# A change to a kernel

A Trainium2 kernel in raw Bass. Each change is traced through the code before it is run; then its result is given, and at the end why.

## The inputs

The reference program's inputs, by name, type and shape:

~~~text
x: float32 [64, 32, 256]
itok_B_0_7: int32 [64]
fside_8xS_0: float32 [8, 32]
itok_B_0_15: int32 [64]
L0_cond_weights: float32 [8, 32, 32]
L0_ffn_U: float32 [8, 256, 64]
L0_ffn_V: float32 [8, 64, 256]
L0_ffn_W1: float32 [256, 256]
L0_ffn_b1: float32 [256]
L0_ffn_W2: float32 [256, 8]
L0_ffn_b2: float32 [8]
L1_cond_W: float32 [16, 256, 256]
L1_cond_b: float32 [16, 256]
L1_ffn_gate_w: float32 [64, 256]
L1_ffn_w_gate: float32 [64, 176, 256]
L1_ffn_w_up: float32 [64, 176, 256]
L1_ffn_w_down: float32 [64, 256, 176]
L1_ffn_sh_gate: float32 [352, 256]
L1_ffn_sh_up: float32 [352, 256]
L1_ffn_sh_down: float32 [256, 352]
~~~

## The kernel

This version passes the check below. Parts that the changes do not touch are left out, as marked.

~~~python
from contextlib import ExitStack
import concourse.bass as bass
from concourse import mybir
F32 = mybir.dt.float32
BF16 = mybir.dt.bfloat16
I32 = mybir.dt.int32
U32 = mybir.dt.uint32
ALU = mybir.AluOpType
ACT = mybir.ActivationFunctionType
AX = mybir.AxisListType
P = 128
B, S, D = 64, 32, 256
N = B * S
NS0, NS1 = 8, 16
K0, R0 = 8, 64
E, TOPK, F, FS = 64, 6, 176, 352
CAP = 2 * ((N * TOPK + E - 1) // E)
DC = D // P
G = 4
GT = N // G
TG = GT // P
TT = N // P
BG = B // G
BT = P // S
KR = K0 * R0
KC = KR // P
TJ = CAP // P
H = P // 2
SPACED = CAP + H
SLOTS = E * SPACED
RW = 272
TOK, WGT, EID = D, D + 1, D + 1 + TOPK
QP = 32
K3 = 3 * QP
SR = 8
UN = 8
FR, FT = P, F - P
CU = 64
WROW = DC * (FR + CU + FT + FR) + D
SCH = [(0, P), (P, P), (2 * P, FS - 2 * P)]
UE = 4
NW = 16
UL = 8
E1 = E + UL
WIDTHS4 = [160, 216, 280, CAP]
WIDTHS5 = [144, 184, 248, 312, CAP]
USED, UNUSED, LANDED = range(3)
READ = 4
assert TJ * P == CAP and G * GT == N
def program(nc, x, xT, idq0, idb0, idb1, w0, fs0, W1, b1, W2, b2, VT, UT, cW, cb, gT, wblk, wdt, sgu, sd, out):
    ctx = ExitStack()
    with ctx:
        def sb(name, shape, dt=F32):
            return ctx.enter_context(nc.sbuf_tensor(name, shape, dt))
        def sem(name):
            return ctx.enter_context(nc.semaphore(name))
        slots_d = nc.dram_tensor("slot_rows", [E1 * SPACED, RW], F32).ap()
        acc = [nc.dram_tensor(f"acc{j}", [N, D], F32).ap() for j in range(2)]
        ident = sb("ident", [P, P])
        identb = sb("identb", [P, P], BF16)
        tri = sb("tri", [P, P], BF16)
        onesb = sb("onesb", [P, P], BF16)
        sel = sb("sel", [3 * K0, KR], BF16)
        iota64 = sb("iota64", [P, E])
        e_off = sb("e_off", [P, E1])
        pcol = sb("pcol", [P, 1])
        iota_i = sb("iota_i", [P, E], I32)
        e_off_i = sb("e_off_i", [P, E1], I32)
        pcol_i = sb("pcol_i", [P, 1], I32)
        tokid = sb("tokid", [P, TT], I32)
        zrow = sb("zrow", [P, D])
        blank = sb("blank", [H, RW])
        i_q0 = sb("i_q0", [P, TT], I32)
        f_q0 = sb("f_q0", [P, TT])
        i_b0 = sb("i_b0", [K3, B], I32)
        i_b1 = sb("i_b1", [K3, B], I32)
        f_b0 = sb("f_b0", [K3, B])
        f_b1 = sb("f_b1", [K3, B])
# ... lines 79 to 125 left out
        OH = sb("OH", [P, TOPK, TG * E])
        M = sb("M", [P, TG * E], BF16)
        mc = sb("mc", [P, TG + 1, E], BF16)
        sa = sb("sa", [P, TG * E])
        sc = sb("sc", [P, TG * E])
        slf = sb("slf", [P, TOPK, TG])
        sli = sb("sli", [P, 2, TOPK, TG], I32)
        sil = sb("sil", [P, len(SCH), GT])
        hs = sb("hs", [P, len(SCH), GT])
        wall = hs[:, 0, 0:NS0 * S].rearrange("p (n s) -> p n s", s=S)
        gath0 = sil[:, 0, 0:TT * S].rearrange("p (t s) -> p t s", s=S)
        wb2 = sb("wb2", [P, 2, WROW])
        wt4 = sb("wt4", [P, UE, D])
        wt_more = sb("wt_more", [P, 3, D])
        facts = sb("facts", [P, 3, E1], I32)
        unused = sb("unused", [P, E1])
        tiles_f = sb("tiles_f", [P, E])
        seen = sb("seen", [P, E])
        fl = sb("fl", [P, E])
        onesf = sb("onesf", [P, E])
        last_wait = sb("last_wait", [P, 2], I32)
        sids = sb("sids", [P, SR, TJ], I32)
        wcol = sb("wcol", [P, SR, TJ])
        wk = sb("wk", [P, TJ, TOPK])
        cw_flat = cw[:, :, :, :].rearrange("p s k n -> p (s k n)")
        xg = cw_flat[:, 0:UE * TJ * RW].rearrange("p (u j d) -> p u j d", j=TJ, d=RW)
        xgT2 = sb("xgT2", [P, 2, DC, CAP])
        xgT = [xgT2[:, 0, :, :], xgT2[:, 1, :, :]] + [t[:, 0:DC * CAP].rearrange("p (k n) -> p k n", n=CAP) for t in (
            x_g[:, :, :].rearrange("p t d -> p (t d)"), xT_g[:, :, :].rearrange("p k n -> p (k n)"))]
        sg = sb("sg", [P, 2, CAP])
        ones_and_sums = xgT2[:, :, :, :].rearrange("p a k n -> p (a k n)").bitcast(BF16)
        OHb = ones_and_sums[:, 0:TOPK * TG * E].rearrange("p (k n) -> p k n", n=TG * E)
        OHt = ones_and_sums[:, TOPK * TG * E:(TOPK + 3) * TG * E].rearrange("p (k n) -> p k n", n=TG * E)
        hh = sb("hh", [P, 2, 2, CAP])
        yo = [t[:, b * TJ * D:(b + 1) * TJ * D].rearrange("p (j d) -> p j d", d=D)
              for t in (sil[:, :, :].rearrange("p c n -> p (c n)"), OH[:, :, :].rearrange("p k n -> p (k n)")) for b in range(2)]
        yin = [cw_flat[:, h * TT * D:(h + 1) * TT * D].rearrange("p (t d) -> p t d", d=D) for h in (1, 0)]
        assert UE * TJ * RW <= TT * D
# ... lines 164 to 167 left out
        wt_later = [W1s[:, 0, :], W1s[:, 1, :]] + [t[:, :, :].rearrange("p t e -> p (t e)") for t in (Ls, Lm)] + [sa[:, :], sc[:, :], wt_more[:, 0, :], wt_more[:, 1, :]]
        wt_later += [past_rows[:, 4 * WROW + i * D:4 * WROW + (i + 1) * D] for i in range(3)] + [wt_more[:, 2, :]]
        wt = [wt4[:, i, :] for i in range(UE)] + wt_later
        bank = [ctx.enter_context(nc.psum_tensor(f"bank{i}", [P, 512], F32)) for i in range(8)]
        bankb = bank[1][:, :].bitcast(BF16)
        COND = [6, 7, 2, 3]
        GUB = [0, 2, 4]
        SDB = [(7, 6), (7, 0)]
        def gcol(b, k, lo, n):
            o = k * (FR + CU + FT + FR) + lo
            return wb[b][:, o:o + n]
        def g_first(b, k): return gcol(b, k, 0, FR)
        def rest(b, k): return gcol(b, k, FR, CU + FT)
        def u_first(b, k): return gcol(b, k, FR + CU + FT, FR)
        def down_first(b): return wb[b][:, WROW - D:WROW]
        s_tick = sem("tick")
        s_const = sem("consts_made")
# ... lines 185 to 194 left out
        s_hp = sem("hidden_in_psum")
# ... lines 196 to 214 left out
        s_cp = sem("cond_rows_in_psum")
# ... lines 216 to 227 left out
        s_pair = sem("slots_ready")
# ... lines 229 to 235 left out
        s_flags = sem("flags_ready")
# ... lines 237 to 241 left out
        s_xg = [sem(f"expert_rows_loaded{i}") for i in range(UE)]
# ... lines 243 to 254 left out
        s_wz2 = sem("later_short_weights_padded")
        s_fin = sem("output_ready")
        s_out = sem("output_stored")
        def by_pieces(eng, used, work, done):
            with eng.If(used > P):
                work(0, P)
                with eng.If(used > P + H):
                    work(1, P)
                    with eng.If(used > 2 * P):
                        with eng.If(used > 2 * P + H):
                            work(2, P)
                        with eng.Else():
                            work(2, H)
                    with eng.Else():
                        eng.sem_inc(done or s_tick, 16)
                with eng.Else():
                    work(1, H)
                    eng.sem_inc(done or s_tick, 16)
            with eng.Else():
                with eng.If(used > H):
                    work(0, P)
                with eng.Else():
                    work(0, H)
                eng.sem_inc(done or s_tick, 32)
        def notes(eng):
            known = {}
            def get(what, e, u):
                lead = u % READ
                if (what, u - lead) not in known:
                    for old in [k for k in known if k[0] == what and k[1] < u - 3 * READ]:
                        del known[old]
                    known[what, u - lead] = nc.values_load_multi_w_load_instructions(
                        facts[0:1, what, bass.ds(e - lead, READ)], engines=[eng.engine],
                        skip_runtime_bounds_check_because="a count of rows clamped to 1 to CAP, or a row number clamped to the table by the minimum with CAP")[1]
                return known[what, u - lead][lead]
            return get
        def all_steps(step):
            for e in range(E):
                step(e, e, first=e == 0)
        def in_rounds(eng, step):
            with eng.Fori(0, E // UL) as i:
                for u in range(UL):
                    step(i * UL + u, u)
        def weights(eng, e, b):
            eng.dma_start(wb[b], wblk[bass.ds(e, 1), :, :].rearrange("a p n -> p (a n)")).then_inc(s_wb[b], 16)
            eng.dma_start(wt[b][0:FT], wdt[bass.ds(e, 1), :, :].rearrange("a p n -> p (a n)")).then_inc(s_wb[b], 16)
        block = ctx.enter_context(nc.Block())
        LAND0 = 6
        @block.sync
        def _(sp):
            sp.sem_inc(s_xp, 2 * UE)
            sp.sem_inc(s_ids2, 2 * UE)
            sp.dma_start(i_q0[:, :], idq0).then_inc(s_ids, 16)
            sp.dma_start(i_b0[:, :], idb0.to_broadcast([K3, B])).then_inc(s_ids, 16)
# ... lines 309 to 322 left out
            def cond_weights(g, t):
                for q in range(BT):
                    m = t * BT + q
                    which = sp.value_load(i_b1[0:1, g * BG + m:g * BG + m + 1], min_val=0, max_val=NS1 - 1)
                    sp.dma_start(cw[:, m, :, :], cW[bass.ds(which, 1), :, :].rearrange("a (k p) n -> p (a k) n", p=P)).then_inc(s_cw[t], 16)
            sp.wait_ge(s_ids, 48)
            for t in range(TG):
# ... lines 330 to 333 left out
            for g in range(G - 1):
                sp.wait_ge(s_mix, 2 * g + 2)
                sp.dma_start(x_g[:, :, :], x[(g + 1) * GT:(g + 2) * GT, :].rearrange("(t p) d -> p t d", p=P)).then_inc(s_x, 16)
                sp.wait_ge(s_x1, 2 * g + 2)
                sp.dma_start(xT_g[:, :, :], xT[:, (g + 1) * GT:(g + 2) * GT].rearrange("(k p) n -> p k n", p=P)).then_inc(s_xT, 16)
                for t in range(TG):
                    sp.wait_ge(s_cp, TG * g + t + 1)
                    cond_weights(g + 1, t)
            sp.wait_ge(s_wz, 1)
            weights(sp, 0, 0)
            weights(sp, 1, 1)
            sp.wait_ge(s_up, DC * G)
            weights(sp, 2, 2)
            weights(sp, 3, 3)
            sp.wait_ge(s_const, 3)
            sp.wait_ge(s_flags, 2)
            get = notes(sp)
            def fill(e, u):
                sp.dma_start(slots_d[bass.ds(get(UNUSED, e, u), H), :], blank[:, :]).then_inc(s_unused[u % UN], 16)
            for e in range(UL):
                fill(e, e)
            sp.wait_ge(s_wz2, 1)
            sp.wait_ge(s_mix, DC * G)
            sp.wait_ge(s_cp, TG * G)
            sp.wait_ge(s_x1p, 2 * G)
            for e in range(UE, NW):
                weights(sp, e, e)
            for g in range(G):
                sp.wait_ge(s_scat[g], 16 * TOPK * TG)
            def loads(e, u):
                def load(j, rows):
                    sp.dma_start(xg[0:rows, u % UE, j, :], slots_d[bass.ds(e * SPACED + j * P, rows), :]).then_inc(s_xg[u % UE], 16)
                used = get(USED, e, u)
                sp.wait_ge(s_unused[u % UN], (16 // UN) * (e - u % UN + UN))
                sp.sem_inc(s_tick, 1)
                by_pieces(sp, used, load, s_xg[u % UE])
            def step(e, u):
                sp.wait_ge(s_xp, 2 * e + 2)
                sp.wait_ge(s_ids2, 2 * e + 2)
                sp.sem_inc(s_tick, 1)
                loads(e, u)
                fill(e + UL, u + UL)
            in_rounds(sp, step)
            for j in range(2):
                sp.wait_ge(s_land, LAND0 + E + 1 + j)
# ... lines 379 to 386 left out
        def _(pool):
# ... lines 388 to 404 left out
            pool.affine_select(out=selv, in_=selv, compare_op=ALU.is_ge, fill=0.0, base=0,
                               pattern=[[-3, K0], [0, R0]], channel_multiplier=1)
            pool.iota(blank[:, TOK:TOK + 1].bitcast(I32), [[0, 1]], base=N, channel_multiplier=1).then_inc(s_const, 1)
            pool.wait_ge(s_const, 3)
            pool.affine_select(out=selv, in_=selv, compare_op=ALU.is_ge, fill=0.0, base=2,
# ... lines 410 to 415 left out
            pool.wait_ge(s_x1, 2)
            pool.wait_ge(s_const, 5)
            for j in range(2):
                pool.dma_start(acc[j].rearrange("(p r) d -> p r d", p=P),
                               zrow[:, :].unsqueeze(1).to_broadcast([P, N // P, D])).then_inc(s_acc[j], 16)
            for g in range(G):
                pool.wait_ge(s_pair, 2 * (g + 1))
                for t in range(TG):
                    for k in range(TOPK):
                        pool.indirect_dma_start(slots_d, bass.IndirectOffsetOnAxis(sli[:, g % 2, k, t:t + 1], 0),
                                                ctok[:, g % 2, t, :], None, bounds_check=SLOTS - 1, oob_is_err=False)\
                            .then_inc(s_scat[g], 16)
            pool.wait_ge(s_flags, 3)
            get = notes(pool)
            def scatters(e, u):
                def scatter(j, rows):
                    if j == 1:
                        pool.wait_ge(s_ys, 2 * e + 3)
                        pool.sem_inc(s_tick, 1)
                    if j == 2:
                        pool.wait_ge(s_yv, e + 2)
                        pool.sem_inc(s_tick, 1)
                    pool.indirect_dma_start(acc[u % 2], bass.IndirectOffsetOnAxis(sids[0:rows, u % SR, j:j + 1], 0),
                                            yo[u % UE][0:rows, j, :], None, bounds_check=N - 1, oob_is_err=False, compute_op=ALU.add).then_inc(s_acc[u % 2], 16)
                used, landed = get(USED, e, u), pool.value_load(facts[0:1, LANDED, bass.ds(e, 1)], min_val=16, max_val=16 * (TJ * E + TJ))
                pool.wait_ge(s_acc[u % 2], landed)
                pool.sem_inc(s_land, 1)
                pool.wait_ge(s_ys, 2 * e + 2)
                pool.sem_inc(s_tick, 1)
                by_pieces(pool, used, scatter, None)
            def step(e, u):
                scatters(e, u)
# ... lines 448 to 453 left out
        def _(act):
            act.sem_inc(s_ys, 1)
            def mixed(g):
                act.wait_ge(s_mix, 2 * g + 1)
                act.activation(h0T[:, 0, :], bank[0][:, :], ACT.Copy).then_inc(s_h0, 1)
            def base_rows(g):
                for h in range(2):
                    act.wait_ge(s_x1p, 2 * g + h + 1)
                    act.activation(base[:, g * TG + 2 * h:g * TG + 2 * h + 2, :],
                                   bank[4 + h][:, :].rearrange("p (t d) -> p t d", d=D), ACT.Copy).then_inc(s_base, 1)
            def hidden(g):
                for c in range(DC):
                    act.wait_ge(s_hp, 2 * g + 1 + c)
                    act.activation(hT[:, c, :], bank[2 + c][:, :], ACT.Relu, bias=b1s[:, c:c + 1]).then_inc(s_h, 1)
            def group(g):
# ... lines 469 to 477 left out
                if g >= 2:
                    act.wait_ge(s_scat[g - 2], 16 * TOPK * TG)
                for t in (0, 2):
                    act.wait_ge(s_cp, TG * g + t + 1)
                    act.activation(ctok[:, g % 2, t, 0:D], bank[COND[t]][:, 0:D], ACT.Copy).then_inc(s_cta, 1)
                act.wait_ge(s_cTp, 2 * g + 1)
# ... lines 484 to 492 left out
            def tokens(e, u):
                act.wait_ge(s_xp, 2 * (e + UE) + 1)
                act.activation(xgT[u % UE][:, 0, :], bank[0][:, 0:CAP], ACT.Copy).then_inc(s_xs, 1)
            mixed(0)
            hidden(0)
            for g in range(G):
                group(g)
            for g in range(G):
                for c, (lo, n) in enumerate(SCH):
                    if g == G - 1 and c == 2:
                        tokens(0, 0)
                    act.wait_ge(s_sh, len(SCH) * g + c + 1)
                    if g:
                        act.wait_ge(s_hs, len(SCH) * (g - 1) + c + 1)
                    act.activation(sil[0:n, c, :], bank[GUB[c]][0:n, :], ACT.Silu).then_inc(s_sil, 1)
                    if g == 0 and c == 1:
                        base_rows(G - 1)
            def step(e, u, first=False):
                if not first:
                    act.wait_ge(s_hh, 2 * e)
                act.wait_ge(s_gu, 3 * e + 1)
                act.activation(sg[:, 0, :], bank[2][:, 0:CAP], ACT.Silu).then_inc(s_sg, 1)
                act.wait_ge(s_gu, 3 * e + 2)
                act.activation(sg[0:FT, 1, :], bank[4][0:FT, 0:CAP], ACT.Silu).then_inc(s_sg, 1)
                if not first:
                    rows_out(e - 1, u - 1)
                if not (isinstance(e, int) and e >= E - 2):
                    tokens(e + 2, u + 2)
                if not first and e - 1 < E - NW:
                    weights(act, e - 1 + NW, (u - 1) % NW)
            def rows_out(e, u):
                act.wait_ge(s_ids2, 2 * (e + UE) + 2)
                act.wait_ge(s_land, LAND0 + e - 1)
                for j in range(2):
                    act.wait_ge(s_dp, 2 * e + 1 + j)
                    act.activation(yo[u % UE][:, j, :], bank[5 + j][:, 0:D], ACT.Copy, scale=wcol[:, u % SR, j:j + 1]).then_inc(s_ys, 1)
            tokens(1, 1)
            all_steps(step)
            rows_out(E - 1, E - 1)
        @block.vector
        def _(dve):
            v = nc.vector
            links = [0]
            def link(ins):
                links[0] += 1
                ins.then_inc(s_v, 1)
                dve.wait_ge(s_v, links[0])
            def mixed(g):
                dve.wait_ge(s_mix, 2 * g + 2)
                v.tensor_copy(h0T[:, 1, :], bank[1][:, :]).then_inc(s_h0, 1)
            dve.sem_inc(s_yv, 1)
            v.memset(mc[:, :, :], 0.0)
            v.memset(unused[:, :], 0.0)
            v.memset(ctok[:, :, :, EID + TOPK:RW], 0.0)
            v.memset(gath0[:, :, :], 0.0)
            v.memset(fs3[:, :], 0.0)
# ... lines 549 to 565 left out
            def mixing(lo, hi):
                for n in range(NS0):
                    link(v.copy_predicated(gath0[:, lo:hi, :], maskq[:, n, lo:hi].unsqueeze(2).to_broadcast([P, hi - lo, S]),
                                           wall[:, n, :].unsqueeze(1).to_broadcast([P, hi - lo, S])))
                for q in range(BT):
                    last = v.tensor_copy(bd[q * S:(q + 1) * S, lo:hi, q * S:(q + 1) * S], gath0[q * S:(q + 1) * S, lo:hi, :])
                last.then_inc(s_dve0, 1)
            def biases(lo, hi):
                v.tensor_tensor(bias0[:, lo:hi, :], f_b0[:, lo:hi].unsqueeze(2).to_broadcast([K3, hi - lo, S]),
                                fs3[:, :].unsqueeze(1).to_broadcast([K3, hi - lo, S]), ALU.mult).then_inc(s_bias0, 1)
            dve.wait_ge(s_wall, 16 * (BT + 1))
            mixing(0, TG)
# ... lines 578 to 586 left out
            def cond_bias():
                dve.wait_ge(s_w, 16 * 8)
                link(v.tensor_copy(cb3[0:NS1, :], cbs[:, :]))
                link(v.tensor_tensor(cbr[:, :], cbs[:, :], cb3[0:NS1, :], ALU.subtract))
                link(v.tensor_copy(cb3[QP:QP + NS1, :], cbr[:, :]))
                link(v.tensor_copy(cbs[:, :], cb3[QP:QP + NS1, :]))
                link(v.tensor_tensor(cbr[:, :], cbr[:, :], cbs[:, :], ALU.subtract))
                v.tensor_copy(cb3[2 * QP:2 * QP + NS1, :], cbr[:, :]).then_inc(s_cb3, 1)
            def shared_hidden(g, c):
                n = SCH[c][1]
                dve.wait_ge(s_sil, len(SCH) * g + c + 1)
                v.tensor_tensor(hs[0:n, c, :], sil[0:n, c, :], bank[GUB[c] + 1][0:n, :], ALU.mult).then_inc(s_hs, 1)
            def shared_add(g, halves=range(2)):
                for h in halves:
                    dve.wait_ge(s_sdp, 2 * g + h + 1)
                    rows2 = base[:, g * TG + 2 * h:g * TG + 2 * h + 2, :]
                    v.tensor_tensor(rows2, rows2, bank[SDB[g == G - 1][h]][:, :].rearrange("p (t d) -> p t d", d=D), ALU.add).then_inc(s_sb, 1)
            def slots_begun():
                link(v.tensor_tensor(sc[:, :], sc[:, :], sa[:, :], ALU.add))
                link(v.tensor_tensor(OH[:, :, :], OHb[:, :, :], sc[:, :].unsqueeze(1).to_broadcast([P, TOPK, TG * E]), ALU.mult))
            def slots_summed(g):
                link(v.reduce_sum(slf[:, :, :], OH[:, :, :].rearrange("p k (t e) -> p k t e", e=E), AX.X))
                v.tensor_copy(sli[:, g % 2, :, :], slf[:, :, :]).then_inc(s_pair, 1)
            def choice_weights(g):
                dve.wait_ge(s_m8e, 2 * g + 2)
                link(v.reduce_sum(zs[:, :], Lm[:, :, :], AX.X))
                link(v.reciprocal(zs[:, :], zs[:, :]))
                link(v.tensor_tensor(v8m[:, :, :], v8m[:, :, :], zs[:, :].unsqueeze(2).to_broadcast([P, TG, 8]), ALU.mult))
                link(v.reduce_sum(s6[:, :], v8m[:, :, 0:TOPK], AX.X))
                link(v.tensor_scalar(s6[:, :], s6[:, :], 1e-20, None, ALU.add))
                link(v.reciprocal(s6[:, :], s6[:, :]))
                v.tensor_copy(ctok[:, g % 2, :, EID:EID + TOPK], i8f[:, :, 0:TOPK])
                v.tensor_tensor(ctok[:, g % 2, :, WGT:WGT + TOPK], v8m[:, :, 0:TOPK],
                                s6[:, :].unsqueeze(2).to_broadcast([P, TG, TOPK]), ALU.mult).then_inc(s_pair, 1)
            def group(g):
                last_group = g == G - 1
# ... lines 623 to 641 left out
                for c in range(KC):
                    if g and c == 2:
                        slots_summed(g - 1)
                    elif c == 2:
                        v.tensor_scalar(ohb[:, :, :], f_b1[:, :].unsqueeze(2).to_broadcast([K3, B, S]), pm[:, 0:1], None, ALU.is_equal).then_inc(s_cb3, 1)
                    dve.wait_ge(s_vx, KC * g + c + 1)
                    dve.wait_ge(s_spr, KC * g + c + 1)
                    v.tensor_tensor(z[:, c, :], spread[:, c % 2, :], bank[4 + c][:, :], ALU.mult).then_inc(s_z, 1)
                if g == 0:
                    biases(BG, B)
                dve.wait_ge(s_xT, 16 * g + 16)
                for c in range(DC):
                    dve.wait_ge(s_up, DC * g + c + 1)
                    v.tensor_tensor(x1T[:, c, :], xT_g[:, c, :], bank[c][:, :], ALU.add).then_inc(s_x1, 1)
                if g >= 2:
                    dve.wait_ge(s_scat[g - 2], 16 * TOPK * TG)
                for t in (1, 3):
                    dve.wait_ge(s_cp, TG * g + t + 1)
                    v.tensor_copy(ctok[:, g % 2, t, 0:D], bank[COND[t]][:, 0:D]).then_inc(s_ctv, 1)
                v.tensor_copy(ctok[:, g % 2, :, TOK].bitcast(I32), tokid[:, g * TG:(g + 1) * TG])
# ... lines 662 to 695 left out
                dve.wait_ge(s_rk, g + 1)
                v.tensor_scalar(sa[:, :], bank[6][:, TG * E:2 * TG * E], float(CAP), float(SLOTS), ALU.is_ge, ALU.mult)
                v.tensor_tensor(sc[:, :].rearrange("p (t e) -> p t e", e=E), bank[6][:, TG * E:2 * TG * E].rearrange("p (t e) -> p t e", e=E),
                                e_off[:, 0:E].unsqueeze(1).to_broadcast([P, TG, E]), ALU.add).then_inc(s_rkr, 1)
                if last_group:
                    last = v.tensor_scalar(unused[:, 0:E], bank[6][:, 0:E], float(CAP), None, ALU.min)
                    last.then_inc(s_fl, 1)
                dve.wait_ge(s_rkr, g + 1)
                if last_group:
                    slots_begun()
                    slots_summed(g)
                    shared_hidden(0, 1)
                    shared_hidden(0, 2)
                    choice_weights(g)
            for g in range(G):
                group(g)
            steps = [1]
            def flink(ins):
                steps[0] += 1
                ins.then_inc(s_fl, 1)
                dve.wait_ge(s_fl, steps[0])
            dve.wait_ge(s_fl, 1)
            v.tensor_scalar(facts[:, USED, 0:E], unused[:, 0:E], 1.0, None, ALU.max).then_inc(s_flags, 1)
            v.tensor_tensor(facts[:, UNUSED, :], unused[:, :], e_off[:, :], ALU.add).then_inc(s_flags, 1)
            v.tensor_scalar(fl[:, :], unused[:, 0:E], P + 0.5, None, ALU.is_ge)
            flink(v.tensor_scalar(tiles_f[:, :], unused[:, 0:E], 2 * P + 0.5, None, ALU.is_ge))
            flink(v.tensor_tensor(tiles_f[:, :], tiles_f[:, :], fl[:, :], ALU.add))
            flink(v.tensor_scalar(tiles_f[:, :], tiles_f[:, :], 1.0, None, ALU.add))
            for u in range(2):
                last = v.tensor_tensor_scan(seen[:, u:E:2], onesf[:, 0:E:2], tiles_f[:, u:E:2], 0.0, ALU.mult, ALU.add)
            flink(last)
            flink(v.tensor_tensor(fl[:, :], seen[:, :], tiles_f[:, :], ALU.subtract))
            v.tensor_scalar(facts[:, LANDED, 0:E], fl[:, :], 16.0, 16.0, ALU.mult, ALU.add)
            v.tensor_scalar(last_wait[:, :], seen[:, E - 2:E], 16.0, 16.0, ALU.mult, ALU.add).then_inc(s_flags, 1)
            dve.wait_ge(s_hp, DC * G)
            dve.wait_ge(s_cp, TG * G)
            dve.wait_ge(s_pair, 2 * G)
            for t in wt_later:
                last = v.memset(t, 0.0)
            last.then_inc(s_wz2, 1)
            dve.wait_ge(s_base, 2 * G)
            shared_add(0)
            def tokens(e, u):
                dve.wait_ge(s_xp, 2 * (e + UE) + 2)
                v.tensor_copy(xgT[u % UE][:, 1, :], bank[1][:, 0:CAP]).then_inc(s_xv, 1)
            for g in range(1, G):
                for c in range(len(SCH)):
                    if g == G - 1 and c == 2:
                        tokens(0, 0)
                    shared_hidden(g, c)
                if g < G - 1:
                    shared_add(g)
            def slots(e, u):
                if not (isinstance(e, int) and e < SR):
                    dve.wait_ge(s_land, LAND0 + e - 6)
                    dve.sem_inc(s_tick, 1)
                v.tensor_copy(sids[:, u % SR, :], xg[:, u % UE, :, TOK].bitcast(I32)).then_inc(s_ids2, 1)
                if u:
                    dve.wait_ge(s_ids2, 2 * (e + UE) + 1)
                    dve.sem_inc(s_tick, 1)
                v.scalar_tensor_tensor(wk[:, :, :], xg[:, u % UE, :, EID:EID + TOPK], iota64[:, bass.ds(e, 1)],
                                       xg[:, u % UE, :, WGT:WGT + TOPK], ALU.is_equal, ALU.mult).then_inc(s_wk, 1)
                dve.wait_ge(s_wk, e + 1)
                dve.sem_inc(s_tick, 1)
                v.reduce_sum(wcol[:, u % SR, :], wk[:, :, :], AX.X).then_inc(s_ids2, 1)
            def rows_out(e, u):
                dve.wait_ge(s_ids2, 2 * (e + UE) + 2)
                dve.wait_ge(s_land, LAND0 + e - 1)
                dve.wait_ge(s_dp, 2 * e + 2)
                v.tensor_scalar(yo[u % UE][:, 2, :], bank[7][:, 0:D], wcol[:, u % SR, 2:3], None, ALU.mult).then_inc(s_yv, 1)
            def step(e, u, first=False):
                dve.wait_ge(s_gu, 3 * e + 2)
                dve.wait_ge(s_sg, 2 * e + 2)
                v.tensor_tensor(hh[0:FT, u % 2, 1, :], sg[0:FT, 1, :], bank[4][CU:CU + FT, 0:CAP], ALU.mult).then_inc(s_hh, 1)
                dve.wait_ge(s_gu, 3 * e + 3)
                v.tensor_tensor(hh[:, u % 2, 0, :], sg[:, 0, :], bank[3][:, 0:CAP], ALU.mult).then_inc(s_hh, 1)
                if not first:
                    rows_out(e - 1, u - 1)
# ... lines 774 to 785 left out
            for j in range(2):
                for q in range(G):
# ... lines 788 to 792 left out
                    part = base[:, q * TG:(q + 1) * TG, :]
                    v.tensor_tensor(part, part, yin[j][:, q * TG:(q + 1) * TG, :], ALU.add).then_inc(s_fin if j else s_cv, 1)
        @block.tensor
        def _(pe):
# ... lines 797 to 799 left out
            def vx_part(o, c):
                return mm(bank[4 + o][:, :], VTs[:, c, o * P:(o + 1) * P], h0T[:, c, :], start=c == 0, stop=c == DC - 1)
            def vx(o):
                vx_part(o, 0)
                vx_part(o, 1).then_inc(s_vx, 1)
            def mix(g):
                pe.wait_ge(s_x, 16 * g + 16)
                for c in range(DC):
                    for t in range(TG):
                        mm(bank[c][:, t * P:(t + 1) * P], x_g[:, t, c * P:(c + 1) * P], bd[:, g * TG + t, :], start=t == 0, stop=False)
                    if g == 0:
                        pe.wait_ge(s_bias0, 1)
                    mm(bank[c][:, :], onesb[0:K3, :], bias0[:, g * BG:(g + 1) * BG, :].rearrange("p b s -> p (b s)"),
                       start=False, stop=True).then_inc(s_mix, 1)
            def base_rows(g):
                for h in range(2):
                    for c in range(DC):
                        for t in (2 * h, 2 * h + 1):
                            last = tr(bank[4 + h][:, (t % 2) * D + c * P:(t % 2) * D + (c + 1) * P], x1T[:, c, t * P:(t + 1) * P], ident[:, :])
                    last.then_inc(s_x1p, 1)
            def layer1(g):
                if g == 0:
                    pe.wait_ge(s_w, 16 * 8)
                pe.wait_ge(s_h0, 2 * g + 2)
                for o in range(DC):
                    for c in range(DC):
                        last = mm(bank[2 + o][:, :], W1s[:, c, o * P:(o + 1) * P], h0T[:, c, :], start=c == 0, stop=c == DC - 1)
                    last.then_inc(s_hp, 1)
                if g:
                    pe.wait_ge(s_base, 2 * g)
                vx(0)
            def group(g):
# ... lines 832 to 848 left out
                def spread_alpha(c):
                    if c >= 2:
                        pe.wait_ge(s_spr, KC * g + c - 1)
                    mm(bank[2 + c % 2][:, :], sel[:, c * P:(c + 1) * P], alT[:, :], start=True, stop=True).then_inc(s_sp, 1)
# ... lines 853 to 865 left out
                def cond(tiles):
# ... lines 867 to 870 left out
                    for c in range(DC):
                        pe.wait_ge(s_x1, 2 * g + c + 1)
                        for t in tiles:
# ... lines 874 to 877 left out
                            if c == DC - 1:
                                last.then_inc(s_cp, 1)
                def condT(t):
                    pe.wait_ge(s_ctv if t % 2 else s_cta, 2 * g + t // 2 + 1)
                    for c in range(DC):
                        last = tr(bank[t // 2][:, c * 2 * P + (t % 2) * P:c * 2 * P + (t % 2 + 1) * P], ctok[:, g % 2, t, c * P:(c + 1) * P], ident[:, :])
                    if t % 2:
                        last.then_inc(s_cTp, 1)
                def router(t):
                    pe.wait_ge(s_cTv if t >= 2 else s_cTa, g + 1)
                    for c in range(DC):
                        last = mm(bank[6][:, t * E:(t + 1) * E], cTs[:, g, c, t * P:(t + 1) * P], gTs[:, c, :], start=c == 0, stop=c == DC - 1)
                    if t == TG - 1:
                        last.then_inc(s_rp, 1)
# ... lines 892 to 921 left out
            def shared_chunk(g, s_):
                lo, n = SCH[s_]
                if g == 0:
                    if s_ == 0:
                        pe.wait_ge(s_ws, 16 * (1 + len(SCH)))
                    if s_ == 2:
                        pe.wait_ge(s_base, 2 * G)
                else:
                    pe.wait_ge(s_hs, len(SCH) * (g - 1) + s_ + 1)
                for a in range(2):
                    for c in range(DC):
                        last = mm(bank[GUB[s_] + a][0:n, :], sgus[:, c, a, lo:lo + n], cTs[:, g, c, :],
                                  start=c == 0, stop=c == DC - 1)
                last.then_inc(s_sh, 1)
            def shared_down(g, tiles):
                for t in tiles:
                    if t == 0:
                        pe.wait_ge(s_hs, len(SCH) * (g + 1))
                    if t % 2 == 0 and g and (g < G - 1 or t == 0):
                        pe.wait_ge(s_sb, 2 * (g - 1) + t // 2 + 1)
                    if t == 2 and g == 0:
                        pe.wait_ge(s_fl, 1)
                    for s_, (lo, n) in enumerate(SCH):
                        last = mm(bank[SDB[g == G - 1][t // 2]][:, (t % 2) * D:(t % 2 + 1) * D], hs[0:n, s_, t * P:(t + 1) * P], sds[0:n, s_, :],
                                  start=s_ == 0, stop=s_ == len(SCH) - 1)
                    if t % 2:
                        last.then_inc(s_sdp, 1)
# ... lines 949 to 953 left out
            shared_chunk(1, 0)
            shared_down(0, range(TG))
            get = notes(pe)
            def tokens(e, u):
                def turn(c, j):
                    return tr(bank[c][:, j * P:(j + 1) * P], xg[:, u % UE, j, c * P:(c + 1) * P], ident[:, :])
                used = get(USED, e, u)
                pe.wait_ge(s_xg[u % UE], (16 * TJ // UE) * (e - u % UE + UE))
                if u:
                    pe.wait_ge(s_xs, e)
                    pe.wait_ge(s_xv, e)
                pe.sem_inc(s_tick, 1)
                with pe.If(used > 2 * P):
                    for c in range(DC):
                        turn(c, 2)
                with pe.Else():
                    pe.sem_inc(s_tick, 1)
                for c in range(DC):
                    turn(c, 0)
                    turn(c, 1).then_inc(s_xp, 1)
            def step(e, u, first=False):
                b = u % NW
                used = get(USED, e, u)
                pe.wait_ge(s_wb[b], 32 * (e // NW + 1))
                if isinstance(e, int) and e == E - 1:
                    pe.wait_ge(s_xs, e + 1)
                    pe.wait_ge(s_xv, e + 1)
                if not first:
                    pe.wait_ge(s_sg, 2 * e - 1)
                pe.sem_inc(s_tick, 1)
                def gate_up(n):
                    for o, w, m in ((2, g_first, FR), (4, rest, CU + FT), (3, u_first, FR)):
                        if not first and o != 2:
                            pe.wait_ge(s_hh, 2 * e - 1 if o == 4 else 2 * e)
                        for c in range(DC):
                            ins = mm(bank[o][0:m, 0:n], w(b, c), xgT[u % UE][:, c, 0:n], start=c == 0, stop=c == DC - 1)
                        ins.then_inc(s_gu, 1)
                def by_widths(widths):
                    if len(widths) == 1:
                        gate_up(widths[0])
                        return
                    mid = len(widths) // 2
                    with pe.If(used > widths[mid - 1]):
                        by_widths(widths[mid:])
                    with pe.Else():
                        by_widths(widths[:mid])
                by_widths(WIDTHS5 if u % 16 < 9 and u > 1 else WIDTHS4)
                if not first:
                    down(e - 1, u - 1)
                if not (isinstance(e, int) and e >= E - 2):
                    tokens(e + 2, u + 2)
                if first:
                    shared_down(G - 1, [0, 1])
            def down(e, u):
                def tile(j):
                    o = bank[5 + j][:, 0:D]
                    mm(o, hh[:, u % 2, 0, j * P:(j + 1) * P], down_first(u % NW), start=True, stop=False)
                    return mm(o, hh[:, u % 2, 1, j * P:(j + 1) * P], wt[u % NW], start=False, stop=True)
                used = get(USED, e, u)
                if u == E - 1:
                    pe.wait_ge(s_hh, 2 * e + 2)
                if isinstance(e, int) and e == 0:
                    pe.wait_ge(s_sb, 2 * (G - 1) + 1)
                pe.wait_ge(s_ys, 2 * e + 1)
                pe.wait_ge(s_yv, e + 1)
                pe.sem_inc(s_tick, 1)
                with pe.If(used > P):
                    tile(0).then_inc(s_dp, 1)
                    with pe.If(used > 2 * P):
                        tile(2)
                    with pe.Else():
                        pe.sem_inc(s_tick, 1)
                    tile(1).then_inc(s_dp, 1)
                with pe.Else():
                    tile(0).then_inc(s_dp, 2)
            for g in range(1, G):
                shared_chunk(g, 1)
                if g == G - 1:
                    pe.wait_ge(s_flags, 2)
                    pe.wait_ge(s_hs, len(SCH) * g + 1)
                    pe.sem_inc(s_tick, 1)
                    tokens(0, 0)
                shared_chunk(g, 2)
                if g < G - 1:
                    shared_chunk(g + 1, 0)
                    shared_down(g, range(TG))
            tokens(1, 1)
            pe.wait_ge(s_hs, len(SCH) * G)
            pe.wait_ge(s_sb, 2 * (G - 1))
            all_steps(step)
            shared_down(G - 1, [2])
            down(E - 1, E - 1)
            shared_down(G - 1, [3])
IN = ["x", "xT", "idq0", "idb0", "idb1", "w0", "fs0", "W1", "b1", "W2", "b2", "VT", "UT", "cW", "cb", "gT", "wblk", "wdt", "sgu", "sd"]
def kernel(x, itok_B_0_7, fside_8xS_0, itok_B_0_15, L0_cond_weights, L0_ffn_U, L0_ffn_V, L0_ffn_W1, L0_ffn_b1,
# ... lines 1049 to 1055 left out
    def packed(w_gate, w_up, w_down):
        g = np.asarray(w_gate).transpose(0, 2, 1).reshape(E, DC, P, F).transpose(0, 2, 1, 3)
        u = np.asarray(w_up).transpose(0, 2, 1).reshape(E, DC, P, F).transpose(0, 2, 1, 3)
        gap = np.zeros((E, P, DC, CU - FT), g.dtype)
        gu = np.concatenate([g, gap, u[..., FR:], u[..., :FR]], axis=3).reshape(E, P, WROW - D)
        d = np.asarray(w_down).transpose(0, 2, 1)
        return np.concatenate([gu, d[:, :FR]], axis=2), d[:, FR:]
# ... lines 1063 to 1079 left out
    for name in IN:
        a = np.ascontiguousarray(arrays[name])
        arrays[name] = a
        aps.append(nc.dram_tensor(f"in_{name}", a.shape, mybir.dt.from_np(a.dtype), kind="ExternalInput").ap())
    out = nc.dram_tensor("out_y", (N, D), F32, kind="ExternalOutput").ap()
# ... lines 1085 to 1088 left out
~~~

## The check

Each version is built for the chip and then run in the instruction-level simulator with its race detector on. The run must end, and the outputs must be finite and agree with the reference within bounds. A version can fail by a data race, a semaphore race, a deadlock, NaN or inf, wrong values, a read of memory that it has not written, or a refusal by the build. The simulator fills memory that was never written with NaN and refuses most reads of bytes that still belong to an earlier tile.

## Change 1, to the kernel above

~~~diff
--- before.py
+++ after.py
@@ -42,9 +42,25 @@
 NW = 16
 UL = 8
 E1 = E + UL
-WIDTHS4 = [160, 216, 280, CAP]
-WIDTHS5 = [144, 184, 248, 312, CAP]
-USED, UNUSED, LANDED = range(3)
+KEY = 256
+HIGH = KEY * 512
+FREE = E - UE
+def rank_of(e):
+    if e == E - 1:
+        return FREE - 1
+    k = (e - UE) // 2
+    return FREE - 2 - k if e % 2 else k
+def most_rows(e):
+    return CAP if e < UE else min(CAP, N * TOPK // (rank_of(e) + 1))
+def widths(e):
+    if e < UE:
+        return [144, 184, 248, 312, CAP]
+    p = (FREE - rank_of(e) - 0.5) / FREE
+    mean = N * TOPK / E
+    usual = mean + mean / 3 * (p ** 0.135 - (1 - p) ** 0.135) / 0.1975
+    top = most_rows(e)
+    return sorted({min(top, max(H, round((usual + more) / 8) * 8)) for more in (-8, 8, 32)} | {top})
+USED, UNUSED, LANDED, EXPERT = range(4)
 READ = 4
 assert TJ * P == CAP and G * GT == N
 def program(nc, x, xT, idq0, idb0, idb1, w0, fs0, W1, b1, W2, b2, VT, UT, cW, cb, gT, wblk, wdt, sgu, sd, out):
@@ -55,6 +71,7 @@
         def sem(name):
             return ctx.enter_context(nc.semaphore(name))
         slots_d = nc.dram_tensor("slot_rows", [E1 * SPACED, RW], F32).ap()
+        by_expert = slots_d.rearrange("(e s) d -> e s d", s=SPACED)
         acc = [nc.dram_tensor(f"acc{j}", [N, D], F32).ap() for j in range(2)]
         ident = sb("ident", [P, P])
         identb = sb("identb", [P, P], BF16)
@@ -137,7 +154,7 @@
         wb2 = sb("wb2", [P, 2, WROW])
         wt4 = sb("wt4", [P, UE, D])
         wt_more = sb("wt_more", [P, 3, D])
-        facts = sb("facts", [P, 3, E1], I32)
+        facts = sb("facts", [P, 4, E1], I32)
         unused = sb("unused", [P, E1])
         tiles_f = sb("tiles_f", [P, E])
         seen = sb("seen", [P, E])
@@ -285,7 +302,7 @@
                         del known[old]
                     known[what, u - lead] = nc.values_load_multi_w_load_instructions(
                         facts[0:1, what, bass.ds(e - lead, READ)], engines=[eng.engine],
-                        skip_runtime_bounds_check_because="a count of rows clamped to 1 to CAP, or a row number clamped to the table by the minimum with CAP")[1]
+                        skip_runtime_bounds_check_because="a count of rows clamped to 1 to CAP, a row number clamped to the table by the minimum with CAP, or the number of an expert")[1]
                 return known[what, u - lead][lead]
             return get
         def all_steps(step):
@@ -346,7 +363,7 @@
             weights(sp, 2, 2)
             weights(sp, 3, 3)
             sp.wait_ge(s_const, 3)
-            sp.wait_ge(s_flags, 2)
+            sp.wait_ge(s_flags, 3)
             get = notes(sp)
             def fill(e, u):
                 sp.dma_start(slots_d[bass.ds(get(UNUSED, e, u), H), :], blank[:, :]).then_inc(s_unused[u % UN], 16)
@@ -357,13 +374,13 @@
             sp.wait_ge(s_cp, TG * G)
             sp.wait_ge(s_x1p, 2 * G)
             for e in range(UE, NW):
-                weights(sp, e, e)
+                weights(sp, get(EXPERT, e, e), e)
             for g in range(G):
                 sp.wait_ge(s_scat[g], 16 * TOPK * TG)
             def loads(e, u):
                 def load(j, rows):
-                    sp.dma_start(xg[0:rows, u % UE, j, :], slots_d[bass.ds(e * SPACED + j * P, rows), :]).then_inc(s_xg[u % UE], 16)
-                used = get(USED, e, u)
+                    sp.dma_start(xg[0:rows, u % UE, j, :], by_expert[bass.ds(expert, 1), j * P:j * P + rows, :].rearrange("a p d -> p (a d)")).then_inc(s_xg[u % UE], 16)
+                used, expert = get(USED, e, u), get(EXPERT, e, u)
                 sp.wait_ge(s_unused[u % UN], (16 // UN) * (e - u % UN + UN))
                 sp.sem_inc(s_tick, 1)
                 by_pieces(sp, used, load, s_xg[u % UE])
@@ -425,7 +442,7 @@
                         pool.indirect_dma_start(slots_d, bass.IndirectOffsetOnAxis(sli[:, g % 2, k, t:t + 1], 0),
                                                 ctok[:, g % 2, t, :], None, bounds_check=SLOTS - 1, oob_is_err=False)\
                             .then_inc(s_scat[g], 16)
-            pool.wait_ge(s_flags, 3)
+            pool.wait_ge(s_flags, 4)
             get = notes(pool)
             def scatters(e, u):
                 def scatter(j, rows):
@@ -519,13 +536,15 @@
                 if not (isinstance(e, int) and e >= E - 2):
                     tokens(e + 2, u + 2)
                 if not first and e - 1 < E - NW:
-                    weights(act, e - 1 + NW, (u - 1) % NW)
+                    weights(act, get(EXPERT, e - 1 + NW, u - 1 + NW), (u - 1) % NW)
             def rows_out(e, u):
                 act.wait_ge(s_ids2, 2 * (e + UE) + 2)
                 act.wait_ge(s_land, LAND0 + e - 1)
                 for j in range(2):
                     act.wait_ge(s_dp, 2 * e + 1 + j)
                     act.activation(yo[u % UE][:, j, :], bank[5 + j][:, 0:D], ACT.Copy, scale=wcol[:, u % SR, j:j + 1]).then_inc(s_ys, 1)
+            act.wait_ge(s_flags, 3)
+            get = notes(act)
             tokens(1, 1)
             all_steps(step)
             rows_out(E - 1, E - 1)
@@ -714,8 +733,43 @@
                 steps[0] += 1
                 ins.then_inc(s_fl, 1)
                 dve.wait_ge(s_fl, steps[0])
+            def in_order():
+                part = [OH[:, :, :].rearrange("p k n -> p (k n)")[:, i * E:(i + 1) * E] for i in range(6)]
+                key, rest, place, ids, count = part[0:5]
+                top, low = part[5][:, 0:E // 2], part[5][:, E // 2:E]
+                flink(v.tensor_scalar(ids, iota64[:, :], -1.0, float(E), ALU.mult, ALU.add))
+                flink(v.scalar_tensor_tensor(key, unused[:, 0:E], float(KEY), ids, ALU.mult, ALU.add))
+                flink(v.tensor_copy(place[:, 0:UE], key[:, 0:UE]))
+                flink(v.memset(key[:, 0:UE], 0.0))
+                flink(v.tensor_scalar(rest, key, -1.0, float(HIGH), ALU.mult, ALU.add))
+                flink(v.memset(rest[:, 0:UE], 0.0))
+                for r in range(FREE // 16 + 1):
+                    v.max(top[:, 8 * r:8 * r + 8], key)
+                    flink(v.max(low[:, 8 * r:8 * r + 8], rest))
+                    if r < FREE // 16:
+                        v.scalar_tensor_tensor(key, key, top[:, 8 * r + 7:8 * r + 8], key, ALU.is_lt, ALU.mult)
+                        flink(v.scalar_tensor_tensor(rest, rest, low[:, 8 * r + 7:8 * r + 8], rest, ALU.is_lt, ALU.mult))
+                v.tensor_copy(place[:, UE:E:2], top[:, 0:FREE // 2])
+                v.tensor_scalar(place[:, UE + 1:E - 1:2], low[:, 1:FREE // 2], -1.0, float(HIGH), ALU.mult, ALU.add)
+                flink(v.tensor_scalar(place[:, E - 1:E], low[:, 0:1], -1.0, float(HIGH), ALU.mult, ALU.add))
+                whole = count.bitcast(I32)
+                flink(v.tensor_scalar(whole, place, 1.0 / KEY, 0.1, ALU.mult, ALU.add))
+                flink(v.tensor_copy(unused[:, 0:E], whole))
+                flink(v.scalar_tensor_tensor(ids, unused[:, 0:E], float(-KEY), place, ALU.mult, ALU.add))
+                flink(v.tensor_scalar(iota64[:, :], ids, -1.0, float(E), ALU.mult, ALU.add))
+                flink(v.tensor_scalar(e_off[:, 0:E], iota64[:, :], float(SPACED), None, ALU.mult))
+            def make_room():
+                dve.wait_ge(s_hp, DC * G)
+                dve.wait_ge(s_cp, TG * G)
+                dve.wait_ge(s_pair, 2 * G)
+                for t in wt_later:
+                    last = v.memset(t, 0.0)
+                last.then_inc(s_wz2, 1)
             dve.wait_ge(s_fl, 1)
+            make_room()
+            in_order()
             v.tensor_scalar(facts[:, USED, 0:E], unused[:, 0:E], 1.0, None, ALU.max).then_inc(s_flags, 1)
+            v.tensor_copy(facts[:, EXPERT, 0:E], iota64[:, :]).then_inc(s_flags, 1)
             v.tensor_tensor(facts[:, UNUSED, :], unused[:, :], e_off[:, :], ALU.add).then_inc(s_flags, 1)
             v.tensor_scalar(fl[:, :], unused[:, 0:E], P + 0.5, None, ALU.is_ge)
             flink(v.tensor_scalar(tiles_f[:, :], unused[:, 0:E], 2 * P + 0.5, None, ALU.is_ge))
@@ -727,12 +781,6 @@
             flink(v.tensor_tensor(fl[:, :], seen[:, :], tiles_f[:, :], ALU.subtract))
             v.tensor_scalar(facts[:, LANDED, 0:E], fl[:, :], 16.0, 16.0, ALU.mult, ALU.add)
             v.tensor_scalar(last_wait[:, :], seen[:, E - 2:E], 16.0, 16.0, ALU.mult, ALU.add).then_inc(s_flags, 1)
-            dve.wait_ge(s_hp, DC * G)
-            dve.wait_ge(s_cp, TG * G)
-            dve.wait_ge(s_pair, 2 * G)
-            for t in wt_later:
-                last = v.memset(t, 0.0)
-            last.then_inc(s_wz2, 1)
             dve.wait_ge(s_base, 2 * G)
             shared_add(0)
             def tokens(e, u):
@@ -963,11 +1011,12 @@
                     pe.wait_ge(s_xs, e)
                     pe.wait_ge(s_xv, e)
                 pe.sem_inc(s_tick, 1)
-                with pe.If(used > 2 * P):
-                    for c in range(DC):
-                        turn(c, 2)
-                with pe.Else():
-                    pe.sem_inc(s_tick, 1)
+                if most_rows(e) > 2 * P:
+                    with pe.If(used > 2 * P):
+                        for c in range(DC):
+                            turn(c, 2)
+                    with pe.Else():
+                        pe.sem_inc(s_tick, 1)
                 for c in range(DC):
                     turn(c, 0)
                     turn(c, 1).then_inc(s_xp, 1)
@@ -988,16 +1037,16 @@
                         for c in range(DC):
                             ins = mm(bank[o][0:m, 0:n], w(b, c), xgT[u % UE][:, c, 0:n], start=c == 0, stop=c == DC - 1)
                         ins.then_inc(s_gu, 1)
-                def by_widths(widths):
-                    if len(widths) == 1:
-                        gate_up(widths[0])
+                def by_widths(each):
+                    if len(each) == 1:
+                        gate_up(each[0])
                         return
-                    mid = len(widths) // 2
-                    with pe.If(used > widths[mid - 1]):
-                        by_widths(widths[mid:])
+                    mid = len(each) // 2
+                    with pe.If(used > each[mid - 1]):
+                        by_widths(each[mid:])
                     with pe.Else():
-                        by_widths(widths[:mid])
-                by_widths(WIDTHS5 if u % 16 < 9 and u > 1 else WIDTHS4)
+                        by_widths(each[:mid])
+                by_widths(widths(e))
                 if not first:
                     down(e - 1, u - 1)
                 if not (isinstance(e, int) and e >= E - 2):
@@ -1019,17 +1068,18 @@
                 pe.sem_inc(s_tick, 1)
                 with pe.If(used > P):
                     tile(0).then_inc(s_dp, 1)
-                    with pe.If(used > 2 * P):
-                        tile(2)
-                    with pe.Else():
-                        pe.sem_inc(s_tick, 1)
+                    if most_rows(e) > 2 * P:
+                        with pe.If(used > 2 * P):
+                            tile(2)
+                        with pe.Else():
+                            pe.sem_inc(s_tick, 1)
                     tile(1).then_inc(s_dp, 1)
                 with pe.Else():
                     tile(0).then_inc(s_dp, 2)
             for g in range(1, G):
                 shared_chunk(g, 1)
                 if g == G - 1:
-                    pe.wait_ge(s_flags, 2)
+                    pe.wait_ge(s_flags, 1)
                     pe.wait_ge(s_hs, len(SCH) * g + 1)
                     pe.sem_inc(s_tick, 1)
                     tokens(0, 0)
~~~

### Trace

1. Hunks in order.
   - Constants: `rank_of`, `most_rows`, `widths`, `EXPERT` = 3.
   - `by_expert`, a view of `slots_d`; `facts` grows from 3 to 4 rows of 72.
   - SP: waits `s_flags` 3, takes experts for `weights` 4..15 and for `loads` from `get(EXPERT, ...)`.
   - Pool: waits `s_flags` 4. ACT: waits 3, and looks up experts for weight blocks 16..63.
   - DVE: `in_order` (scratch in `OH`; rewrites `unused`, `iota64`, `e_off`), `make_room` moved ahead, one more `s_flags` increment.
   - PE: third tile omitted where `most_rows(e) <= 256`, new widths, `s_flags` wait 1.

2. Places. FREE = 60. Even e: e=4 has rank 0, e=62 has rank 29. Odd e: e=5 has rank 58, e=61 has rank 30; e=63 has rank 59. All 60 ranks are distinct. The bound 12288 // (rank+1) is right for a descending list: rank 59 gives 204, rank 46 gives 261, rank 47 gives 256. Omitting tile 2 for rank 47 and above therefore loses no row.

3. Does the sort deliver that order? `key` = count*256 + 64 - e, at most 98368, exact in fp32 and distinct. Places 0..3 are copied to `place` and zeroed in `key`. `rest` = 131072 - key, with its first four zeroed. Rounds r = 0..3 fill 32 columns of `top` and `low`; 30 are used. `place[:, 4:64:2]` has 30 elements from `top[0:30]`; `place[:, 5:63:2]` has 29 from `low[1:30]`; place 63 gets `low[0]`, the smallest. This matches `rank_of`.

4. Does decoding survive either rounding to int32? place/256 + 0.1 is count plus at most 0.25 + 0.1 = 0.35, so truncation and nearest both give the count. Then `ids` = place - 256*count, and `iota64` = 64 - ids, the expert number. `e_off[:, 0:E]` is that times SPACED, while columns 64..71 keep the spare offsets. `facts` UNUSED stays right.

5. Same-engine dependencies in `in_order`. The unlinked `v.max(top...)` is followed by a linked `v.max(low...)`; VectorE is strict FIFO and the `s_fl` wait on the later instruction precedes the masks. The unlinked mask of `key` is likewise followed by a linked mask of `rest`. The unlinked `place` writes touch disjoint columns, and the next linked write precedes their read.

6. Scratch bytes: `OH` flattened is 1536 columns; the six parts take 384. The last reader printed is `slots_summed(G-1)`, closed by `link`. `OH` next serves as `yo[2]`, `yo[3]`, written by ACT only after `s_ids2` and `s_dp` counts that descend from the flags.

7. Flags: USED 1, EXPERT 2, UNUSED 3, `last_wait` 4, all from DVE. PE needs only USED and waits 1; SP and ACT wait 3; Pool needs LANDED and waits 4. The moved `make_room` waits for `s_hp` 8, `s_cp` 16, `s_pair` 8. PE raises the first two without needing `s_flags`, whose first PE wait comes in `shared_chunk` work at g = 3. No cycle shows. Parts of the `group` functions are left out.

8. `facts[:, EXPERT, 64:72]` is never written. Does any load reach it? SP's `loads` stops at e = 63, whose block of four is 60..63; ACT's last is e-1+16 = 63. UNUSED alone reaches 71 and is written over all of E1. Nothing reads the gap.

9. The lookup cache. `get` keys by `(what, u - lead)` and loads only `if (what, u - lead) not in known`. On SP, `weights(sp, get(EXPERT, e, e), e)` for e = 4..15 runs before the loop and creates keys (EXPERT,4), (EXPERT,8), (EXPERT,12). Do they disappear? Deletion needs k[1] < u - 12: at u = 8 that is below -4, at u = 12 below 0. None goes.

10. `in_rounds` is `with eng.Fori(0, E // UL) as i`, a body traced once with u = 0..7 and e = i*8 + u. At u = 0, (EXPERT,0) is absent, so a load at `i*8` is emitted in the loop (its deletion bound is -12). At u = 4, (EXPERT,4) is present: no load is emitted and the four registers from before the loop are used. The same holds for u = 5, 6, 7.

11. Is that also true of the older keys? `fill(e, e)` for e = 0..7 creates (UNUSED,0) and (UNUSED,4), but the loop calls `fill(e + UL, u + UL)`, giving keys 8 and 12, first met inside the loop. (USED,0) and (USED,4) are also first met there. Only EXPERT collides.

12. Trips. i = 0, u = 4..7: places 4..7, right. i = 1, u = 4: `used` is place 12's, but `by_expert[bass.ds(expert, 1), ...]` reads place 4's expert. `wcol` compares with `iota64[12]`, so tokens that did not choose place 12's expert get weight 0, and that expert's own tokens are mostly lost. i = 7, u = 7: place 63 reads place 7's expert. Half of each round from i = 1 is wrong: 28 places.

13. What do the wrong rows contain? A region has its count of rows plus the 64 blank rows of `fill`. Place 5 is the second smallest, and odd places rise towards the middle. By the spread coded in `widths` (mean 192, deviation about 64), place 5 has about 66 rows and is written to about row 130. Place 29 (rank 46) has about 143, so `by_pieces` loads 128 + 64 = 192 rows. Rows near 130..191 of place 5's region were never written and hold NaN. Place 61, near 192, asks for at least 192.

14. Where does the NaN go? It enters `xg`; `wk` multiplies a NaN weight by the comparison's 0 and gives NaN; `turn` sends the rows through PE into `xgT`, then Silu and `hh`. A NaN id lies beyond N-1 for the scatter's bounds check, so those rows' scatters are dropped, but the NaN has already turned up on the way.

15. Does the wrong region race? All `s_scat` groups are waited for before the loop, and fills of places 4..7 are waited for through `s_unused` in round 0. The reads are ordered.

16. Weighing: the stale (EXPERT,4) registers are certain on every schedule. From i = 1 they make values silently wrong, which only the final comparison would show. With the routing spread that the code expects, a middle round brings unwritten NaN rows into computation before that. NaN on the way is forecast first; plain wrong values are the alternative if such rows are tolerated.

Verdict before the run: it produces NaN or inf (chance of passing: 4 in 100).

### Result

The version produced NaN or inf.

~~~text
NonfiniteError: slot_rows has 7888 nan elements, 45.3125%
~~~

## Trying a fix

Step 10 found it: the loop reuses SP's (EXPERT,4) registers. `slot_rows` is the table loaded into `xg`. 7888 NaNs are 29 rows of RW = 272; 45.3125% makes the read 64 rows, an H piece. Each traced loop needs a cache without lookups from before it.

~~~diff
--- before.py
+++ after.py
@@ -391,4 +391,5 @@
                 loads(e, u)
                 fill(e + UL, u + UL)
+            get = notes(sp)
             in_rounds(sp, step)
             for j in range(2):
~~~

`loads` and `fill` look up `get` when called, so the loop body starts with an empty `known` and emits its own EXPERT loads at `i * UL` and `i * UL + 4`. The UNUSED and USED keys of the loop were already first met inside it. Count plus 64 blank rows then covers every piece. The risks are register pressure on SP, if dropped values stay allocated, and a fault in the sort or the narrower widths that the NaN hid. Chance of passing: 85 in 100.

The patched version passed the check.

The run confirms the cure in the simulator; the patched version was not run on a chip. The change keeps its sorted places, and no wait is added. Only the lookups that SP repeats for (EXPERT, 4) are given up. The try's "Each traced loop needs a cache without lookups from before it" asks too much: `fill(e, e)` left (UNUSED, 0) and (UNUSED, 4) harmlessly. No other printed place needs mending.

## Why change 1 failed

A cached lookup made before a `Fori` may be reused in its body only if its place does not depend on the loop variable, because `in_rounds` traces that body once. The rule comes from the code of `notes` and `in_rounds`. Before the change `loads` took its region from `e * SPACED`, which the loop advanced. A chip would be harmed too: it would take the wrong expert's rows and leave the right ones out (not run).

The trace in hindsight. The forecast was right, and for the real cause. Steps 9, 10 and 12 decided it and hold. Step 13 supplied the unwritten rows; its "about 66 rows" is an estimate from `widths`. The size of the piece likely points instead to a region of 99 rows, written to row 162 and read at rows 128 to 191, which sorting allows for place 5 or 7. The message names no place. The simulator objected at the read of `slot_rows`, before the arithmetic of step 14 and the final comparison. Step 7 rested partly on left-out parts of `group`; the patched version keeps that flag order and the moved `make_room`, so no deadlock lay there in the simulator.

To carry over. When a cached register lookup gains calls before a loop whose body is traced once, compare the cache keys made before the loop with those asked for inside it. A shared key leaves the loop with values from before it.
